# A change to a kernel

A Trainium2 kernel in raw Bass. Each change is traced through the code before it is run; then its result is given, and at the end why.

## The inputs

From the reference program:

~~~python
kernel_name = 'mk_decoder_postln_d2_seqx_r4_229e72'
~~~

The reference program's inputs, by name, type and shape:

~~~text
x: float32 [4, 512, 256]
ctx_1024: float32 [4, 1601, 256]
fside_1xSxS2_0: float32 [1, 512, 1601]
mask_BxS2_if1: int32 [4, 1601]
L0_attn_theta_K: float32 [256, 256]
L0_attn_theta_V: float32 [256, 256]
L0_attn_theta_Q: float32 [256, 256]
L0_attn_W0: float32 [256, 256]
L0_attn_b0: float32 [256]
L0_xattn_W1: float32 [256, 256]
L0_xattn_b1: float32 [256]
L0_xattn_W2: float32 [256, 256]
L0_xattn_b2: float32 [256]
L0_ffn_Wr: float32 [256, 8]
L0_ffn_br: float32 [8]
L0_ffn_Wi: float32 [8, 256, 1024]
L0_ffn_bi: float32 [8, 1024]
L0_ffn_Wg: float32 [8, 256, 1024]
L0_ffn_bg: float32 [8, 1024]
L0_ffn_Wo: float32 [8, 1024, 256]
L0_ffn_bo: float32 [8, 256]
L0_ffn_gamma: float32 [8, 256]
L0_ffn_beta: float32 [8, 256]
L1_attn_w_qkv: float32 [768, 256]
L1_attn_w_out: float32 [256, 256]
L1_xattn_Wq: float32 [256, 256]
L1_xattn_bq: float32 [256]
L1_xattn_Wk: float32 [256, 256]
L1_xattn_bk: float32 [256]
L1_xattn_Wv: float32 [256, 256]
L1_xattn_bv: float32 [256]
L1_xattn_Wo: float32 [256, 256]
L1_xattn_bo: float32 [256]
L1_ffn_ln_gamma: float32 [256]
L1_ffn_ln_beta: float32 [256]
L1_ffn_fc1_q: int32 [256, 1024]
L1_ffn_fc1_scales: float32 [2, 1024]
L1_ffn_fc1_bias: float32 [1024]
L1_ffn_fc2_q: int32 [1024, 256]
L1_ffn_fc2_scales: float32 [8, 256]
L1_ffn_fc2_bias: float32 [256]
~~~

## The kernel

This version passes the check below. Parts that the changes do not touch are left out, as marked.

~~~python
import math
from contextlib import ExitStack
import numpy as np
import concourse.bass as bass
from concourse import mybir
P = 128
B, S, D = 4, 512, 256
T = B * S
NT = T // P
KD = D // P
TPB = S // P
S2 = 1601
NK2 = (S2 + P - 1) // P
F = 1024
NF = F // P
E = 8
# ... lines 17 to 19 left out
F16 = mybir.dt.float16
BF16 = mybir.dt.bfloat16
I32 = mybir.dt.int32
# ... lines 23 to 26 left out
class Norm:
    def __init__(self, ctx, nc, name, X, eps, side=None):
        self.nc, self.X, self.eps = nc, X, eps
        sb = lambda n, s: ctx.enter_context(nc.sbuf_tensor(f"{name}_{n}", s, F32, side=side))
        sem = lambda n: ctx.enter_context(nc.semaphore(f"{name}_{n}"))
# ... lines 32 to 45 left out
    def statistics(self, dve, c, sum_ready, first=0, per=1):
        for t in range(c * TPB, (c + 1) * TPB):
            dve.wait_ge(sum_ready, first + t // per + 1)
# ... lines 49 to 57 left out
    def inverse_deviation(self, pool, c, tiles=None):
        first, end = tiles or (c * TPB, (c + 1) * TPB)
        g = slice(first, end)
        pool.wait_ge(self.mv_ready, end)
# ... lines 62 to 81 left out
    def finish(self, dve, sum_ready, first=0, out=None):
# ... lines 83 to 89 left out
        nc.tensor.matmul(bank, ident, x, start=True, stop=True)
# ... lines 91 to 98 left out
def copy_turned(nc, act, dst, banks, c, turned, copied):
    for h in range(KD):
        act.wait_ge(turned, KD * c + h + 1)
        nc.scalar.activation(dst[:, h, c * S:(c + 1) * S], banks[h][:], ACT.Copy).then_inc(copied, 1)
# ... lines 103 to 105 left out
def phase_ttt(nc, ctx, dram, X, XT, ident, early):
    sb = lambda n, s, dt=F32: ctx.enter_context(nc.sbuf_tensor(f"A_{n}", s, dt))
    sem = lambda n: ctx.enter_context(nc.semaphore(f"A_{n}"))
# ... lines 109 to 126 left out
    loaded, small_loaded, x_loaded = sem("loaded"), sem("small_loaded"), sem("x_loaded")
# ... lines 128 to 163 left out
    with nc.Block() as block:
        @block.sync
        def _(sp):
# ... lines 167 to 176 left out
            sp.dma_start(ident[:], dram["identity"]).then_inc(loaded, 16)
# ... lines 178 to 185 left out
        def _(pe):
            mm = nc.tensor.matmul
# ... lines 188 to 287 left out
            def solve(n):
# ... lines 289 to 294 left out
                mm(banks[2 + n % 2][:, 0:D], YI[:, b, i * P:(i + 1) * P], R[:, n % 2, :], start=True, stop=True).then_inc(u_ready, 1)
# ... lines 296 to 300 left out
            pe.wait_ge(loaded, 16)
# ... lines 302 to 316 left out
        def _(act):
# ... lines 318 to 334 left out
            def place_blocks(b):
                act.wait_ge(cleared, 1)
                act.wait_ge(inv_ready, small_steps - B + b + 1)
                for h, r in enumerate(halves):
                    nc.scalar.activation(full(b, h, h), view(XY[:, b, 1, :])[r], ACT.Copy).then_inc(blocks_placed, 1)
            for n, (m, b) in enumerate(steps):
# ... lines 341 to 344 left out
                nc.scalar.activation(P1[r, n % 4, :], banks[n % 2][r, 0:TPB * HB], ACT.Copy).then_inc(cx_copied, 1)
# ... lines 346 to 350 left out
            for n, (b, i) in enumerate(blocks):
                act.wait_ge(u_ready, n + 1)
                nc.scalar.activation(U[:, b * TPB + i, :], banks[2 + n % 2][:, 0:D], ACT.Copy).then_inc(u_copied, 1)
# ... lines 354 to 469 left out
HALVES = SLOTS // P
TILES = (2 * T + E * (SLOTS - 1)) // SLOTS
COLS = TILES * HALVES
PAIRS = 2 * NT
# ... lines 474 to 476 left out
PIECE = WCOL // PIECES
W_SLOTS = 3
# ... lines 479 to 486 stand in the diff
TABLE_W = max(w.stop for w in TABLE.values())
SPLIT_FROM = 8
# ... lines 489 to 491 left out
RING_SLOTS = 6
PART_SLOTS = 4
# ... lines 494 to 498 left out
class Early:
    def __init__(self, ctx, nc, dram):
        self.nc, self.dram = nc, dram
        sb = lambda n, s, dt=F32: ctx.enter_context(nc.sbuf_tensor(f"early_{n}", s, dt))
        sem = lambda n: ctx.enter_context(nc.semaphore(f"early_{n}"))
        self.G, self.g = sb("G", [P, KD, D]), sb("g", [P, KD])
        self.ctxT, self.bias, self.more = sb("ctxT", [P, 2, S2]), sb("bias", [P, S2]), sb("more", [P, 2, S2])
        self.more_loaded = [sem(f"more_loaded{i}") for i in range(2)]
        self.T_parts, self.q_parts = sb("T_parts", [P, 2, KD, S2], F16), sb("q_parts", [P, 2, KD, S], F16)
        self.T_high, self.T_low, self.asked, self.q_high, self.q_low = (sem(n) for n in ("T_high", "T_low", "asked", "q_high", "q_low"))
        self.w_loaded, self.ctx_loaded, self.bias_loaded = sem("w_loaded"), sem("ctx_loaded"), sem("bias_loaded")
        self.product, self.copied, self.bias_scaled = sem("product"), sem("copied"), sem("bias_scaled")
        self.loaded, self.scaled, self.high, self.low, self.stored = (sem(f"split_{n}") for n in ("loaded", "scaled", "high", "low", "stored"))
    def places(self, W1, W2T, small, W12, free):
# ... lines 513 to 515 left out
        self.parts = free[:, 1, 0:PIECE].bitcast(F16).rearrange("p (a w) -> p a w", a=2)
    def sync(self, sp):
        dram = self.dram
# ... lines 519 to 524 left out
        sp.dma_start(self.bias[:], dram["fside"][0:P]).then_inc(self.bias_loaded, 16)
    def sync_pieces(self, sp, steps_done, steps):
        for n in range(SPLIT_FROM):
            if n:
                sp.wait_ge(self.low, n)
            e, q = divmod(n, PIECES)
            sp.dma_start(self.w, self.dram["w_experts"][e, :, q * PIECE:(q + 1) * PIECE]).then_inc(self.loaded, 16)
# ... lines 532 to 542 left out
    def store(self, sp, n):
        e, q = divmod(n, PIECES)
# ... lines 545 to 556 left out
    def scalar(self, act, banks, kind):
        a = self.nc.scalar.activation
        q = Q_SCALE * float(D) ** -0.5
        for h in range(2):
            act.wait_ge(self.product, 2 * kind + h + 1)
            if kind == 0:
                o = a(self.W12[:, h, :], banks[h][:, 0:D], ACT.Copy)
# ... lines 564 to 570 left out
    def context_high(self, act, k):
        act.wait_ge(self.ctx_loaded, 16 * KD)
        self.nc.scalar.activation(self.T_parts[:, 0, k, :], self.ctxT[:, k, :], ACT.Copy, scale=C_SCALE).then_inc(self.T_high, 1)
# ... lines 574 to 583 left out
    def queries_high(self, act, banks):
        for m in range(KD):
            act.wait_ge(self.asked, m + 1)
            self.nc.scalar.activation(self.q_parts[:, 0, m, :], banks[m][:], ACT.Identity, bias=self.g[:, m:m + 1]).then_inc(self.q_high, 1)
# ... lines 588 to 592 left out
    def scale_bias(self, pool):
        pool.wait_ge(self.bias_loaded, 16)
        self.nc.gpsimd.tensor_scalar(self.bias[:], self.bias[:], S_SCALE, 0.0, ALU.mult, ALU.add).then_inc(self.bias_scaled, 1)
    def piece(self, pool, n, step):
        g = self.nc.gpsimd
        if step == 0:
            pool.wait_ge(self.loaded, 16 * (n + 1))
# ... lines 600 to 608 left out
class Route:
    def __init__(self, ctx, nc, dram, XT):
        self.nc, self.dram, self.XT = nc, dram, XT
        sb = lambda n, s, dt=F32: ctx.enter_context(nc.sbuf_tensor(f"route_{n}", s, dt, side="right"))
        sem = lambda n: ctx.enter_context(nc.semaphore(f"route_{n}"))
# ... lines 614 to 616 left out
        self.loaded, self.x_stored = sem("loaded"), sem("x_stored")
        self.routed, self.logits_ready, self.top_ready = sem("routed"), sem("logits_ready"), sem("top_ready")
        self.index_ready, self.index_known = sem("index_ready"), sem("index_known")
    def sync(self, sp):
        sp.dma_start(self.Wr[:], self.dram["L0_ffn_Wr"]).then_inc(self.loaded, 16)
        sp.dma_start(self.br[:], self.dram["L0_ffn_br"]).then_inc(self.loaded, 16)
        sp.dma_start(self.lanes[:], self.dram["moe_lanes"]).then_inc(self.loaded, 16)
    def tensor(self, pe, c, out, tiles=range(TPB)):
        if c == 0:
            pe.wait_ge(self.loaded, 48)
# ... lines 627 to 631 left out
    def vector(self, dve, c, out, nth=None, first=0, end=TPB):
        v, u, nth, tiles = self.nc.vector, c % 2, c if nth is None else nth, range(first, end)
        dve.wait_ge(self.routed, nth + 1)
        v.tensor_tensor(self.logits[:, u, first:end], out[:, first * E:end * E].rearrange("p (t e) -> p t e", e=E),
                        self.br[:].rearrange("p (a e) -> p a e", a=1).broadcast_to([P, end - first, E]), ALU.add).then_inc(self.logits_ready, 1)
        dve.wait_ge(self.logits_ready, nth + 1)
        for t in tiles:
            v.max(self.top8[:, c * TPB + t, :], self.logits[:, u, t, :]).then_inc(self.top_ready, 1)
        dve.wait_ge(self.top_ready, c * TPB + end)
# ... lines 641 to 644 left out
        dve.wait_ge(self.index_ready, c * TPB + end)
        v.tensor_copy(self.index_f[:, c * TPB + first:c * TPB + end, :], self.index8[:, first:end, 0:2]).then_inc(self.index_known, 1)
# ... lines 647 to 649 left out
        self.first = len(self.jobs)
# ... lines 651 to 671 left out
def phase_cross0(nc, ctx, dram, X, XT, ident, early, route):
    sb = lambda n, s, dt=F32: ctx.enter_context(nc.sbuf_tensor(f"B_{n}", s, dt))
    sem = lambda n: ctx.enter_context(nc.semaphore(f"B_{n}"))
# ... lines 675 to 677 left out
    bias = sb("bias", [P, TPB - 1, S2])
# ... lines 679 to 685 left out
    ring = [ctx.enter_context(nc.psum_tensor(f"B_ring{i}", [P, S], F32)) for i in range(3)]
# ... lines 687 to 689 left out
    last_turned, last_copied = sem("last_turned"), sem("last_copied")
    piece_loaded, w_stored, bias_loaded = sems("piece_loaded", RING_SLOTS), sems("w_stored", PART_SLOTS), sems("bias_loaded", TPB)
# ... lines 692 to 711 left out
    use = {u: r for r, u in enumerate(uses)}
# ... lines 713 to 741 left out
    with nc.Block() as block:
        @block.sync
        def _(sp):
            def load(j):
                job = jobs[j]
                to, signal = place(j), piece_loaded[j % RING_SLOTS]
                if job[0] == "W":
                    e, q = divmod(job[1], PIECES)
                    sp.dma_start(to[:, 0:PIECE], dram["w_experts"][e, :, q * PIECE:(q + 1) * PIECE]).then_inc(signal, 16)
                elif job[0] == "T":
                    sp.dma_start(to, dram["ctxT"][job[1], job[2] * P:(job[2] + 1) * P]).then_inc(signal, 16)
                else:
                    k0, k1 = N_PIECES[job[2]]
                    if k1 < NK2:
                        sp.dma_start(to[:, 0:(k1 - k0) * D].rearrange("p (k d) -> p k d", d=D),
                                     dram["ctx"][job[1], k0 * P:k1 * P].rearrange("(k p) d -> p k d", p=P)).then_inc(signal, 16)
                    else:
                        sp.dma_start(to[0:key_rows(k0), 0:D], dram["ctx"][job[1], k0 * P:S2]).then_inc(signal, 16)
# ... lines 760 to 764 left out
            for j in range(4, len(jobs) + RING_SLOTS):
# ... lines 766 to 771 left out
                if j < 4 + TPB - 1:
                    t = j - 3
                    sp.dma_start(bias[:, t - 1, :], dram["fside"][t * P:(t + 1) * P]).then_inc(bias_loaded[t], 16)
# ... lines 775 to 779 left out
        def _(pe):
            mm = nc.tensor.matmul
            def ring_free(r):
                if r >= 3:
                    pe.wait_ge(ring_high, highs(r - 2))
                    pe.wait_ge(ring_low, lows(r - 2))
                    if routes(r - 2):
                        pe.wait_ge(route.logits_ready, routes(r - 2))
# ... lines 788 to 794 left out
            def scores(n, chunks):
                b, t = divmod(n, TPB)
                if chunks[0] == 0:
                    pe.wait_ge(scores_read, n)
                    if t == 0 and b >= 1:
                        wait_split(pe, pieces.index[("T", b, KD - 1)])
                        pe.wait_ge(ring_low, lows(use[("q", b, KD - 1)] + 1))
                for c in chunks:
                    w = min(S, S2 - c * S)
                    q = 0
                    for k in range(KD):
                        for x, y in ((0, 0), (1, 0), (0, 1)):
                            last = mm(scores_ps[:, c * S:c * S + w], q2_parts[b % 2][:, x, k, t * P:(t + 1) * P],
# ... lines 808 to 811 left out
            def turn_probs(n, g):
                r = use[("p", n, g)]
                ring_free(r)
                for q, kt in enumerate(groups[g]):
                    rows = key_rows(kt)
                    last = nc.tensor.transpose(ring[r % 3][0:rows, q * P:(q + 1) * P], probs[:, n % 2, kt * P:kt * P + rows], ident[:])
                last.then_inc(ring_ready, 1)
            def turn_x(c):
                pe.wait_ge(norm.normed, (c + 1) * TPB)
                for h in range(KD):
                    r = use[("x", c, h)]
                    ring_free(r)
                    for t in range(TPB):
                        last = nc.tensor.transpose(ring[r % 3][:, t * P:(t + 1) * P], X[:, c * TPB + t, h * P:(h + 1) * P], ident[:])
                    last.then_inc(ring_ready, 1)
            def attend(n):
                b, t = divmod(n, TPB)
# ... lines 829 to 832 left out
                pe.wait_ge(ring_low, lows(use[("p", n, 3)] + 1))
                if n >= 2:
                    pe.wait_ge(sum_ready, n - 1)
                for kt in range(NK2):
                    rows = key_rows(kt)
                    for i, (x, y) in enumerate(((0, 0), (1, 0), (0, 1))):
                        last = mm(av_ps[:, n % 2, :], PT[0:rows, n % 2, x, kt, :], N_parts[0:rows, b % 2, y, kt, :],
# ... lines 840 to 843 left out
            for n in range(NT):
                b, t = divmod(n, TPB)
# ... lines 846 to 857 left out
                if t == ROUTE_AT and b >= 1:
                    ring_free(use[("r", b - 1, 0)])
                    pe.wait_ge(ring_high, highs(use[("x", b - 1, KD - 1)] + 1))
                    route.tensor(pe, b - 1, route_ps(b - 1))
                attend(n)
            def turn_last(h, tiles):
                r = use[("x", B - 1, h)]
                for t in tiles:
                    last = nc.tensor.transpose(ring[r % 3][:, t * P:(t + 1) * P], X[:, (B - 1) * TPB + t, h * P:(h + 1) * P], ident[:])
                return last
            pe.wait_ge(norm.normed, NT - 1)
            for h in range(KD):
                ring_free(use[("x", B - 1, h)])
                turn_last(h, range(TPB - 1)).then_inc(last_turned, 1)
            spin(nc, scores_ps[:, 0:S], ident[:], XT[:, 0, 0:S], 1)
            ring_free(use[("r", B - 1, 0)])
            pe.wait_ge(last_copied, 2)
            route.tensor(pe, B - 1, route_ps(B - 1), range(TPB - 1))
            pe.wait_ge(norm.normed, NT)
# ... lines 877 to 882 stand in the diff
            k0, k1 = groups[g][0], groups[g][-1] + 1
            r = key_rows(k1 - 1) if k1 - k0 == 1 else P
            bank = ring[use[("p", n, g)] % 3]
            return PT[0:r, n % 2, a, k0:k1, :], bank[0:r, 0:(k1 - k0) * P].rearrange("p (k c) -> p k c", c=P)
        @block.scalar
        def _(act):
            a = nc.scalar.activation
            def split_high(j):
                i = pieces.weights_before(j)
                if jobs[j][0] == "W":
# ... lines 893 to 895 left out
                    a(w_parts[:, i % PART_SLOTS, 0, :], place(j)[:, 0:PIECE], ACT.Copy, scale=W_SCALE).then_inc(high, 1)
                else:
                    (to_high, _), part = halves(jobs[j])
                    wait_landed(act, j)
                    a(to_high, part(place(j)), ACT.Copy, scale=C_SCALE).then_inc(high, 1)
            def queries(b):
                for m in range(KD):
                    r = use[("q", b, m)]
# ... lines 904 to 906 left out
                    a(q2_parts[b % 2][:, 0, m, :], ring[r % 3][:], ACT.Identity, bias=early.g[:, m:m + 1]).then_inc(ring_high, 1)
            def exponentials(n):
                act.wait_ge(max_ready, n + 1)
                a(probs[:, n % 2, :], probs[:, n % 2, :], ACT.Exp, bias=neg_top[:, n % 2:n % 2 + 1], scale=1.0 / S_SCALE,
                  accum_out=total[:, n % 2:n % 2 + 1]).then_inc(probs_ready, 1)
            def round_probs(n, g):
                act.wait_ge(ring_ready, highs(use[("p", n, g)] + 1))
# ... lines 914 to 917 left out
            def normalize(c):
                act.wait_ge(shift_ready, 2 * (c + 1))
                for t in range(c * TPB, (c + 1) * TPB):
                    a(X[:, t, :], X[:, t, :], ACT.Identity, bias=shift[:, t:t + 1], scale=norm.rstd[:, t:t + 1]).then_inc(norm.normed, 1)
# ... lines 922 to 931 stand in the diff
                    act.wait_ge(ring_ready, highs(r + 1))
                    a(XT[:, h, c * S:(c + 1) * S], ring[r % 3][:], ACT.Copy).then_inc(ring_high, 1)
# ... lines 934 to 937 left out
            for n in range(NT):
                b, t = divmod(n, TPB)
# ... lines 940 to 946 left out
                    queries(b + 1)
                if t == NORM_AT and b >= 1:
# ... lines 949 to 956 stand in the diff
            g = nc.gpsimd
            def split(job):
# ... lines 959 to 970 left out
            def scale_bias(t):
                pool.wait_ge(bias_loaded[t], 16)
                x = bias[:, t - 1, :]
# ... lines 974 to 991 left out
        def _(dve):
# ... lines 993 to 1002 left out
            def queries(b):
                for m in range(KD):
                    r = use[("q", b, m)]
                    dve.wait_ge(ring_high, highs(r + 1))
                    v.scalar_tensor_tensor(q2_parts[b % 2][:, 1, m, :], ring[r % 3][:], early.g[:, m:m + 1], q2_parts[b % 2][:, 0, m, :],
                                           ALU.add, ALU.subtract).then_inc(ring_low, 1)
            def maximum(n):
                t, i = n % TPB, slice(n % 2, n % 2 + 1)
# ... lines 1011 to 1018 left out
            def inverse(n):
                i = slice(n % 2, n % 2 + 1)
# ... lines 1021 to 1024 left out
            def rest_probs(n, g):
                dve.wait_ge(ring_high, highs(use[("p", n, g)] + 1))
# ... lines 1027 to 1036 left out
            for n in range(NT):
                b, t = divmod(n, TPB)
# ... lines 1039 to 1054 left out
                if t == ROUTE_AT and b >= 1:
                    route.vector(dve, b - 1, route_ps(b - 1))
                if n > NT - TPB:
                    norm.statistics_of(dve, n - 1, sum_ready)
# ... lines 1059 to 1075 stand in the diff
        self.dram = dram
        self.y_rows = nc.dram_tensor("y_rows", (PAIRS * P + COLS * P, D), F32, kind="Internal").ap()
        self.scattered = [ctx.enter_context(nc.semaphore(f"carried_scattered{i}")) for i in range(N_SLOTS)]
        self.w_loaded = ctx.enter_context(nc.semaphore("carried_w_loaded"))
    def place(self, ctx, nc):
        sb = lambda n, s, dt=F32: ctx.enter_context(nc.sbuf_tensor(f"carried_{n}", s, dt, side="right"))
        self.N, self.target_i = sb("N", [P, N_SLOTS, D]), sb("target_i", [P, COLS], I32)
        self.share = sb("share", [P, 2, NT])
        self.w, self.tri = sb("w", [P, KD, 3 * D]), sb("tri", [P, 2, P], F16)
# ... lines 1085 to 1087 left out
    def all_scattered(self, eng):
        for i in range(N_SLOTS):
            eng.wait_ge(self.scattered[i], 16 * len(range(i, COLS, N_SLOTS)))
def phase_moe(nc, ctx, held, dram, X, XT, ident, gathered, carried, route):
    sb = lambda n, s, dt=F32: ctx.enter_context(nc.sbuf_tensor(f"C_{n}", s, dt))
    ps = lambda n, s: ctx.enter_context(nc.psum_tensor(f"C_{n}", s, F32))
    sem = lambda n: held.enter_context(nc.semaphore(f"C_{n}"))
    sems = lambda n, k: [sem(f"{n}{i}") for i in range(k)]
    y_rows, scattered, N, target_i = carried.y_rows, carried.scattered, carried.N, carried.target_i
    table, prefix = sb("table", [P, TABLE_W]), sb("prefix", [P, 2, P], F16)
    lists = sb("lists", [P, (P + COLS) * GROUP + PAIRS], F16)
    rows_list = lists[:, 0:P * GROUP].rearrange("p (c n) -> p c n", n=GROUP)
    cols_list = lists[:, P * GROUP:(P + COLS) * GROUP].rearrange("p (c n) -> p c n", n=GROUP)
    codes_list = lists[:, (P + COLS) * GROUP:].rearrange("p (g n) -> p g n", n=GROUP)
    bias = sb("bias", [P, E, 2 * NF])
    const = lambda n: table[:, TABLE[n]]
    top8, index_f, share = route.top8, route.index_f, carried.share
    chosen, mask = sb("chosen", [P, 2, E, NT]), sb("mask", [P, E, NT], F16)
    upto, before = sb("upto", [P, E * NT]), sb("before", [P, E * NT])
    count, more, need, ends, shift = sb("count", [P, E]), sb("more", [P, E, E]), sb("need", [P, E]), sb("ends", [P, E]), sb("shift", [P, E])
    ones = sb("ones", [P, E * NT])
# ... lines 1109 to 1117 stand in the diff
    past, expert, expert_i = sb("past", [P, TILES, E]), sb("expert", [P, TILES]), sb("expert_i", [P, TILES], I32)
    W = sb("W", [P, W_SLOTS, 2, WCOL], F16)
    tail, b_cols = sb("tail", [P, W_SLOTS, 3, D]), sb("b_cols", [P, W_SLOTS, 2 * NF])
    xs = sb("xs", [P, X_SLOTS, HALVES, D])
    x_high, x_low = sb("x_high", [P, 2, KD, SLOTS], F16), sb("x_low", [P, 2, KD, SLOTS], F16)
    gelu, gate, h = (sb(n, [P, 2, 2, SLOTS]) for n in ("gelu", "gate", "h"))
    h_high, h_low = sb("h_high", [P, 2, NF, SLOTS], F16), sb("h_low", [P, 2, NF, SLOTS], F16)
# ... lines 1125 to 1127 left out
    small_ps = ps("small", [P, S])
    prefix_ps, total_ps = (small_ps[:, i * P:(i + 1) * P] for i in range(1, 3))
    found_ps = small_ps[:, 3 * P:3 * P + 2 * COLS]
# ... lines 1131 to 1137 stand in the diff
    in_col_ready, rows_known, difference_ready = sem("in_col_ready"), sem("rows_known"), sem("difference_ready")
    source_ready, target_ready, expert_ready, share_ready = sem("source_ready"), sem("target_ready"), sem("expert_ready"), sem("share_ready")
    w_loaded, tail_loaded = sems("w_loaded", W_SLOTS), sems("tail_loaded", W_SLOTS)
# ... lines 1141 to 1143 left out
    y2_ready, base_ready, r_ready = sem("y2_ready"), sem("base_ready"), sem("r_ready")
    stats_ready, mv_ready, ve_ready, rstd_ready = sem("stats_ready"), sem("mv_ready"), sem("ve_ready"), sem("rstd_ready")
    n_ready, g_ready, b_ready = sem("n_ready"), sem("g_ready"), sem("b_ready")
# ... lines 1147 to 1154 stand in the diff
                u = s % W_SLOTS
                e = sp.value_load(expert_i[0:1, s:s + 1], min_val=0, max_val=E - 1)
# ... lines 1157 to 1164 left out
                sp.dma_start(b_cols[:, u], bias[:, ds(e, 1), :].rearrange("p e j -> p (e j)")).then_inc(tail_loaded[u], 16)
            carried.load_weights(sp)
        @block.tensor
# ... lines 1168 to 1174 stand in the diff
            mm(prefix_ps, prefix[:, 0, :], flat, start=True, stop=True).then_inc(counted, 1)
            spin(nc, y_ps[0][:].rearrange("p a s -> p (a s)"), ident[:], XT[:, 0, 0:S], 7)
            pe.wait_ge(part_ready, 1)
# ... lines 1178 to 1186 stand in the diff
                if s >= 1:
                    pe.wait_ge(x_low_ready, s)
# ... lines 1189 to 1192 left out
            def first(s, j):
# ... lines 1194 to 1199 left out
                for i in range(2):
                    parts = [(k, a, x) for k in range(KD) for a, x in ((0, x_high), (0, x_low), (1, x_high))]
                    for q, (k, a, x) in enumerate(parts):
                        at_w = (i * KD + k) * F + j * P
                        last = mm(y_ps[n % Y_BANKS][:, i, :], W[:, u, a, at_w:at_w + P], x[:, s % 2, k, :],
                                  start=(q == 0), stop=(q == len(parts) - 1))
                last.then_inc(y_ready, 1)
            def second(s, q):
# ... lines 1208 to 1210 left out
                for j in range(NF):
# ... lines 1212 to 1214 left out
                    for i, (hp, a) in enumerate(((h_high, 0), (h_high, 1), (h_low, 0))):
                        last = mm(y2_ps[q][:], hp[:, s % 2, j, q * P:(q + 1) * P], W[:, u, a, at_w:at_w + D],
# ... lines 1217 to 1220 left out
            for s in range(TILES + 1):
                if s < TILES:
                    first(s, 0)
                    first(s, 1)
                if s >= 1:
                    second(s - 1, 0)
                if s < TILES:
                    first(s, 2)
# ... lines 1229 to 1232 left out
                if s < TILES:
                    for j in range(3, NF):
                        first(s, j)
        @block.scalar
        def _(act):
            act.wait_ge(in_col_ready, 1)
            nc.scalar.activation(found[:, :, 0], in_col[:], ACT.Copy, scale=const("part")).then_inc(part_ready, 1)
            act.wait_ge(difference_ready, 1)
            nc.scalar.activation(share[:, 1, :], share[:, 1, :], ACT.Exp).then_inc(exp_ready, 1)
            def round_x(s):
# ... lines 1243 to 1245 left out
                nc.scalar.activation(x_high[:, s % 2], xT_ps[:], ACT.Copy).then_inc(x_high_ready, 1)
            def gates(s, j):
                n, u = s * NF + j, s % W_SLOTS
                pair, i = divmod(n, 2)
# ... lines 1250 to 1254 left out
                nc.scalar.activation(gelu[:, pair % 2, i, :], y_ps[n % Y_BANKS][:, 0, :], ACT.Gelu, bias=b_cols[:, u, j:j + 1],
                                     scale=1.0 / W_SCALE).then_inc(gelu_ready, 1)
                nc.scalar.activation(gate[:, pair % 2, i, :], y_ps[n % Y_BANKS][:, 1, :], ACT.Tanh, bias=b_cols[:, u, NF + j:NF + j + 1],
                                     scale=0.5 / W_SCALE).then_inc(gate_ready, 1)
            def round_h(s, q):
# ... lines 1260 to 1263 left out
                nc.scalar.activation(h_high[:, s % 2, 2 * q:2 * q + 2, :], h[:, pair % 2], ACT.Copy).then_inc(h_high_ready, 1)
# ... lines 1265 to 1283 left out
        def _(pool):
            g = nc.gpsimd
            g.memset(neg_half[:], -0.5).then_inc(const_ready, 1)
            g.memset(eps[:], 1e-12).then_inc(const_ready, 1)
            g.memset(ones[:], 1.0).then_inc(const_ready, 1)
            pool.wait_ge(const_ready, 3)
            def gather(s):
                if s == 0:
                    pool.wait_ge(route.x_stored, 16 * B)
# ... lines 1293 to 1332 left out
        def _(dve):
            v = nc.vector
            wide = lambda ap, *shape: ap.broadcast_to([P, *shape])
# ... lines 1336 to 1341 left out
            dve.wait_ge(route.index_known, B + 1)
            for k in range(2):
                done(v.tensor_tensor(chosen[:, k], wide(route.lanes[:].rearrange("p (e a) -> p e a", a=1), E, NT),
# ... lines 1345 to 1352 stand in the diff
            settled()
            done(v.tensor_tensor(before[:], upto[:], total_ps, ALU.subtract))
            settled()
            upto_e, before_e = (x[:].rearrange("p (e t) -> p e t", t=NT) for x in (upto, before))
# ... lines 1357 to 1362 stand in the diff
            done(v.tensor_reduce(need[:], more[:], AX_X, ALU.add))
            settled()
            done(v.tensor_tensor_scan(ends[:], need[:], ones[:, 0:E], 0.0, ALU.add, ALU.mult))
            settled()
            done(v.tensor_tensor(need[:], ends[:], need[:], ALU.subtract))
            done(v.tensor_tensor(past[:], wide(const("tiles").rearrange("p (s a) -> p s a", a=1), TILES, E),
                                 wide(ends[:].rearrange("p (a e) -> p a e", a=1), TILES, E), ALU.is_ge))
            settled()
            done(v.scalar_tensor_tensor(shift[:], need[:], float(SLOTS), before_e[:, :, 0], ALU.mult, ALU.subtract))
# ... lines 1372 to 1377 stand in the diff
                done(v.tensor_tensor(at_k[:, k], chosen[:, k], at[:], ALU.mult))
            settled()
            done(v.tensor_reduce(slot[:].rearrange("p (k t) -> p k t", k=2), at_k[:].rearrange("p k e t -> p k t e"), AX_X, ALU.add))
            settled()
            done(v.tensor_copy(slot_i[:], slot[:]))
            settled()
            done(v.tensor_scalar(col_row_i[:, 0], slot_i[:], 7, None, ALU.arith_shift_right))
            done(v.tensor_scalar(col_row_i[:, 1], slot_i[:], P - 1, None, ALU.bitwise_and))
# ... lines 1386 to 1399 stand in the diff
            settled()
            done(v.scalar_tensor_tensor(source[:], code[:], float(P), found_ps[:, 0:COLS], ALU.mult, ALU.add))
# ... lines 1402 to 1405 left out
            done(v.tensor_scalar(empty[:], found_ps[:, COLS:], 0.0, None, ALU.is_equal))
# ... lines 1407 to 1491 left out
        self.loaded, self.early, self.stored = loaded, early, stored
# ... lines 1493 to 1495 left out
        sb = lambda n, s, dt=F32: ctx.enter_context(nc.sbuf_tensor(f"{name}_{n}", s, dt))
# ... lines 1497 to 1513 left out
        for sem, count in self.stored:
# ... lines 1515 to 1523 left out
class Heads:
# ... lines 1525 to 1542 left out
        self.ring = 18
        sb = lambda n, s, dt=F32: ctx.enter_context(nc.sbuf_tensor(f"{name}_{n}", s, dt))
        ps = lambda n, s, dt=F32: ctx.enter_context(nc.psum_tensor(f"{name}_{n}", s, dt))
        sem = lambda n: ctx.enter_context(nc.semaphore(f"{name}_{n}"))
# ... lines 1547 to 1604 left out
        through = [item for item in self.walk() if item[0] in "MBRT"]
# ... lines 1606 to 1621 left out
        last = max(k for k in range(self.n_scores) if k % self.ring == i)
# ... lines 1623 to 1642 left out
    def maxima_of(self, pe, n, m):
        g, i, p, qt, c = self.max_parts(m)
        slot = g % self.slots
        if i == 0:
            pe.wait_ge(self.places.loaded[slot], self.turn_of(g) * self.places.loads)
        if n >= 2:
            pe.wait_ge(self.read, n - 1)
        bank, k0 = self.max_ps[n % 2], c * (self.cw - 1)
# ... lines 1651 to 1675 left out
    def scores_of(self, pe, s):
        g, first, w = self.op_parts(s)
# ... lines 1678 to 1690 left out
    def bias_scores(self, pe, s):
        g, first, w = self.op_parts(s)
# ... lines 1693 to 1737 left out
    def copy_sums(self, act, g):
# ... lines 1739 to 1741 left out
        self.nc.scalar.activation(self.av[:], self.av_ps[:], ACT.Copy).then_inc(self.av_copied, 1)
# ... lines 1743 to 1745 left out
        before = self.tiles_before(g, i + w - 1)
# ... lines 1747 to 1777 left out
    def copy_rows(self, dve, n, g):
# ... lines 1779 to 1781 left out
        self.nc.vector.tensor_copy(self.neg_rows[:, g % 2, :], self.max_ps[n % 2][0:STRIPS * 2 * TPB, 0, 0:P // 2].bitcast(F16)).then_inc(self.read, 1)
    def divide(self, dve, n, g):
# ... lines 1784 to 1788 left out
        v.tensor_tensor(self.ATT[:, :, g * STRIPS * DH:(g + 1) * STRIPS * DH].rearrange("p t (u d) -> p t u d", d=DH), token[:, :, :, 0:DH],
                        self.inv[:].rearrange("p t (u a) -> p t u a", a=1).broadcast_to([P, TPB, STRIPS, DH]), ALU.mult).then_inc(self.read, 1)
# ... lines 1791 to 1803 left out
class OutProjection:
    def __init__(self, ctx, nc, name, X, XT, ATT, ident, WoT, bias, side=None):
        self.nc, self.X, self.XT, self.ATT, self.ident, self.WoT, self.bias, self.name = nc, X, XT, ATT, ident, WoT, bias, name
        sem = lambda n: ctx.enter_context(nc.semaphore(f"{name}_{n}"))
        sb = lambda n, shape: ctx.enter_context(nc.sbuf_tensor(f"{name}_{n}", shape, F32, side=side))
        self.norm = Norm(ctx, nc, f"{name}_norm", X, LN_EPS, side)
        self.loaded, self.turned, self.copied = sem("loaded"), sem("turned"), sem("copied")
# ... lines 1811 to 1813 left out
        if bias is not None:
            self.bo, self.bv = sb("bo", [P, D]), sb("bv", [P, KD])
            self.shift_ready, self.bias_ready, self.based = sem("shift_ready"), sem("bias_ready"), sem("based")
# ... lines 1817 to 1820 left out
    def sync(self, sp):
        sp.dma_start(self.W[:], self.WoT.rearrange("(k p) d -> p k d", p=P)).then_inc(self.loaded, 16)
        if self.bias is not None:
            bo, bv = self.bias
            sp.dma_start(self.bo[:], bo.partition_broadcast(P)).then_inc(self.loaded, 16)
            sp.dma_start(self.bv[:], bv).then_inc(self.loaded, 16)
# ... lines 1827 to 1835 left out
    def shift(self, pe):
        pe.wait_ge(self.loaded, self.need)
# ... lines 1838 to 1840 left out
    def project(self, pe, c):
        pe.wait_ge(self.copied, KD * (c + 1))
        if c == 0:
            pe.wait_ge(self.loaded, self.need)
            if self.bias is not None:
                pe.wait_ge(self.bias_ready, 1)
# ... lines 1847 to 1877 left out
    def shifted(self, dve):
        dve.wait_ge(self.shift_ready, 1)
        self.nc.vector.tensor_tensor(self.bo[:], self.out_ps[0][:, 0, :], self.bo[:], ALU.add).then_inc(self.bias_ready, 1)
    def base(self, pool, c):
        pool.wait_ge(self.bias_ready, 1)
        x = self.X[:, c * TPB:(c + 1) * TPB, :]
        self.nc.gpsimd.tensor_tensor(x, x, self.bo[:].rearrange("p (a d) -> p a d", a=1).broadcast_to([P, TPB, D]), ALU.add).then_inc(self.based, 1)
# ... lines 1885 to 1899 left out
class FeedForwardWeights:
    def __init__(self, ctx, nc, dram, XT, dst, loaded, stored):
        self.nc, self.dst, self.loaded, self.stored = nc, dst, loaded, stored
        sem = lambda n: ctx.enter_context(nc.semaphore(f"W_{n}"))
        self.src = ((dram["L1_ffn_fc2_q"], dram["L1_ffn_fc2_scales"]), (dram["L1_ffn_fc1_q"], dram["L1_ffn_fc1_scales"]))
        self.q, self.w = XT[:, 0, :], XT[:, 1, :]
        self.parts = ctx.enter_context(nc.sbuf_tensor("W_parts", [P, 2, KD * F], F16, side="right"))
        self.shifted, self.scaled, self.high, self.low = (sem(n) for n in ("shifted", "scaled", "high", "low"))
    def load(self, pool, i):
# ... lines 1909 to 1912 left out
        pool.dma_start(self.q.bitcast(I32).rearrange("p (k f) -> p k f", f=width), q.rearrange("(k p) f -> p k f", p=P)).then_inc(self.loaded, 16)
        pool.dma_start(self.w.rearrange("p (k f) -> p k f", f=width), scales.partition_broadcast(P)).then_inc(self.loaded, 16)
    def split(self, pool, i):
        g = self.nc.gpsimd
        pool.wait_ge(self.loaded, 32 * (i + 1))
        g.tensor_scalar(self.q, self.q.bitcast(I32), -128.0, 1.0, ALU.add, ALU.mult).then_inc(self.shifted, 1)
# ... lines 1919 to 1941 left out
class LastStart:
    def __init__(self, ctx, nc, dram, X, XT, ATT, ident, weights):
        sb = lambda n, s, dt=F32: ctx.enter_context(nc.sbuf_tensor(f"F_{n}", s, dt, side="right"))
        sem = lambda n: ctx.enter_context(nc.semaphore(f"F_{n}"))
        self.nc, self.dram, self.X, self.XT, self.ATT, self.ident, self.weights = nc, dram, X, XT, ATT, ident, weights
        self.after = OutProjection(ctx, nc, "Eo", X, XT, ATT, ident, dram["cross_WoT"], (dram["bo"], dram["bv"]), "right")
# ... lines 1948 to 1953 left out
        self.after.turn_ps = [banks[0][:, h, :] for h in range(KD)]
        self.after.out_ps = [banks[1][:, i, :].rearrange("p (q d) -> p q d", d=D) for i in range(2)]
# ... lines 1956 to 1969 left out
    def tensor(self, pe, item):
# ... lines 1971 to 1975 left out
        if kind == "project":
            j = at[0]
            pe.wait_ge(self.after.copied, KD * (2 * j // TPB + 1))
            pe.wait_ge(self.after.bias_ready, 1)
# ... lines 1980 to 1996 left out
        v, after = self.nc.vector, self.after
# ... lines 1998 to 2032 left out
        after, norm_in = self.after, self.norm_in
# ... lines 2034 to 2074 left out
def phase_self(nc, ctx, dram, X, XT, ident, ATT, carried, loaded):
    qd, kd = (nc.dram_tensor(f"D_{n}", (3, UNITS, DH, S), F16, kind="Internal").ap() for n in ("qd", "kd"))
# ... lines 2077 to 2082 left out
    with ExitStack() as own:
        sb = lambda n, s, dt=F32: own.enter_context(nc.sbuf_tensor(f"D_{n}", s, dt))
        sem = lambda n: own.enter_context(nc.semaphore(f"D_{n}"))
# ... lines 2086 to 2103 left out
        with nc.Block(no_gpsimd_drain=True) as block:
# ... lines 2105 to 2123 left out
            def _(pe):
                mm = nc.tensor.matmul
# ... lines 2126 to 2155 left out
            def _(act):
                def high(b, n):
# ... lines 2158 to 2160 left out
                    nc.scalar.activation(parts[:, n, 0, :], banks[n][:], ACT.Copy, scale=factor[items[n][0]]).then_inc(high_ready[n], 1)
# ... lines 2162 to 2168 left out
                nc.scalar.activation(w_high[:], w[:], ACT.Copy, scale=W_SCALE).then_inc(w_high_ready, 1)
# ... lines 2170 to 2244 left out
def phase_cross1(nc, ctx, last, dram, X, XT, ident, ATT, weight_parts, loaded, weights_moved):
    qd = nc.dram_tensor("E_qd", (2 * 3, UNITS, DH // 2, S), F16, kind="Internal").ap()
    kd = nc.dram_tensor("E_kd", (2 * 3, UNITS, DH // 2, S2), F16, kind="Internal").ap()
# ... lines 2248 to 2269 left out
    with ExitStack() as own:
        sb = lambda n, s, dt=F32: own.enter_context(nc.sbuf_tensor(f"E_{n}", s, dt))
        sem = lambda n: own.enter_context(nc.semaphore(f"E_{n}"))
# ... lines 2273 to 2283 left out
        after = OutProjection(own, nc, "Do", X, XT, ATT, ident, dram["self_WoT"], None)
# ... lines 2285 to 2297 left out
        with nc.Block(no_gpsimd_drain=True) as block:
            @block.sync
            def _(sp):
# ... lines 2301 to 2325 left out
                def store(p):
                    b, n, c0, w = part_of(p)
                    if n is not None:
                        sp.wait_ge(row_ready, n + 1)
                        sp.dma_start(mask_rows[b, :, :, c0:c0 + w], mask_row[:, n % 2:n % 2 + 1, 0:w].broadcast_to([1, 2, w])).then_inc(row_stored[n % 2], 16)
                    sp.wait_ge(low_ready, p + 1)
                    dst, first, last = (qd, slice(2, 6), slice(0, 2)) if n is None else (kd, slice(0, 4), slice(4, 6))
# ... lines 2333 to 2346 left out
            def _(pe):
                mm = nc.tensor.matmul
# ... lines 2349 to 2389 left out
            def _(act):
# ... lines 2391 to 2399 left out
                def row(n):
# ... lines 2401 to 2404 left out
                    nc.scalar.activation(mask_row[:, n % 2, 0:w], keep[0:1, n % 2, 0:w], ACT.Copy, bias=-MASK, scale=MASK / SCALE).then_inc(row_ready, 1)
# ... lines 2406 to 2444 left out
            def _(dve):
# ... lines 2446 to 2455 left out
                for n in range(ITEMS):
                    b, kn, c0, w = part_of(n)
                    bias = bq if kn is None else bk
# ... lines 2459 to 2494 left out
def phase_last(nc, ctx, dram, X, XT, ident, ATT, weight_parts, out, start):
    sb = lambda n, s, dt=F32: ctx.enter_context(nc.sbuf_tensor(f"F_{n}", s, dt))
    ps = lambda n, s: ctx.enter_context(nc.psum_tensor(f"F_{n}", s, F32))
    sem = lambda n: ctx.enter_context(nc.semaphore(f"F_{n}"))
# ... lines 2499 to 2502 left out
    after, norm_in, gamma, beta, HT, HT_parts = start.after, start.norm_in, start.gamma, start.beta, start.HT, start.HT_parts
# ... lines 2504 to 2513 left out
    with nc.Block() as block:
# ... lines 2515 to 2525 left out
        def _(pe):
            mm = nc.tensor.matmul
# ... lines 2528 to 2575 left out
        def _(act):
            def turn(c):
                for h in range(KD):
# ... lines 2579 to 2581 left out
                    nc.scalar.activation(HT[:, c % 2, h, :], turn_ps[h][:], ACT.Identity,
                                         bias=beta[:, h:h + 1], scale=gamma[:, h:h + 1]).then_inc(copied, 1)
                act.wait_ge(copied, KD * (c + 1))
                nc.scalar.copy(HT_parts[:, c, 0], HT[:, c % 2]).then_inc(ht_high, 1)
            def sigmoid(n):
# ... lines 2587 to 2589 left out
                nc.scalar.activation(sig[:, n % 2, :], y1_ps[n % 2][:], ACT.Sigmoid, bias=b1[:, n % NF:n % NF + 1]).then_inc(sig_ready, 1)
# ... lines 2591 to 2693 left out
def lay_out(a, columns):
# ... lines 2695 to 2713 left out
    moe_table = np.concatenate([np.broadcast_to(parts[n], (P, w.stop - w.start)) for n, w in TABLE.items()], axis=1).astype(np.float32)
    moe_lists = np.tile(np.concatenate([np.repeat(np.arange(P), GROUP), np.repeat(np.arange(COLS), GROUP), np.arange(PAIRS) + 1]), (P, 1)).astype(np.float16)
    moe_prefix = np.stack([i < j, np.ones((P, P), bool)], axis=1).astype(np.float16)
# ... lines 2717 to 2753 left out
def build_program(nc, dram, out):
    with ExitStack() as ctx:
        X = ctx.enter_context(nc.sbuf_tensor("X", [P, NT, D], F32))
        XT = ctx.enter_context(nc.sbuf_tensor("XT", [P, KD, T], F32))
# ... lines 2758 to 2762 left out
        self_loaded, cross_loaded = ([ctx.enter_context(nc.semaphore(f"{name}_loaded{i}")) for i in range(slots)] for name, slots in (("Dh", 4), ("Eh", 3)))
        weights_moved = [ctx.enter_context(nc.semaphore(f"W_{n}")) for n in ("loaded", "stored")]
        carried = Carried(ctx, nc, dram)
        routed = ExitStack()
        route = Route(routed, nc, dram, XT)
# ... lines 2768 to 2798 left out
    arrays, dram = {}, {}
# ... lines 2800 to 2802 left out
        dram[name] = nc.dram_tensor(f"in_{name}_dram", v.shape, mybir.dt.from_np(v.dtype), kind="ExternalInput").ap()
# ... lines 2804 to 2807 left out
~~~

## The check

Each version is built for the chip and then run in the instruction-level simulator with its race detector on. The run must end, and the outputs must be finite and agree with the reference within bounds. A version can fail by a data race, a semaphore race, a deadlock, NaN or inf, wrong values, a read of memory that it has not written, or a refusal by the build. The simulator fills memory that was never written with NaN and refuses most reads of bytes that still belong to an earlier tile.

## Change 1, to the kernel above

~~~diff
--- before.py
+++ after.py
@@ -479,8 +479,10 @@
 X_SLOTS = 4
 N_SLOTS = 4
 Y_BANKS = 4
-GROUP = 8
-ROW_GROUPS = PAIRS // GROUP
+GROUP = 2
+SETS = PAIRS // GROUP
+ROW_GROUPS = 4
+ROW_SETS = SETS // ROW_GROUPS
 TABLE = {}
 for _name, _width in (("steps", E), ("tiles", TILES), ("part", 1), ("spare", COLS)):
     TABLE[_name] = slice(sum(w.stop - w.start for w in TABLE.values()), sum(w.stop - w.start for w in TABLE.values()) + _width)
@@ -877,6 +879,7 @@
             for h in range(KD):
                 turn_last(h, [TPB - 1]).then_inc(last_turned, 1)
             pe.wait_ge(last_copied, 4)
+            pe.wait_ge(route.logits_ready, B)
             route.tensor(pe, B - 1, route_ps(B - 1), [TPB - 1])
             spin(nc, scores_ps[:, 0:S], ident[:], XT[:, 0, 0:S], 1)
         def prob_group(n, g, a):
@@ -922,10 +925,10 @@
             def store_rows(c):
                 act.wait_ge(norm.normed, (c + 1) * TPB)
                 act.dma_start(dram["x_rows"][c * S:(c + 1) * S].rearrange("(t p) d -> p t d", p=P), X[:, c * TPB:(c + 1) * TPB, :]).then_inc(route.x_stored, 16)
-            def turned_last(n, first, end):
-                r = use[("x", B - 1, 0)]
-                act.wait_ge(last_turned, 2 * n + 1)
-                a(XT[:, 0, (B - 1) * S + first * P:(B - 1) * S + end * P], ring[r % 3][:, first * P:end * P], ACT.Copy).then_inc(last_copied, 1)
+            def turned_last(h, n, first, end):
+                r = use[("x", B - 1, h)]
+                act.wait_ge(last_turned, 2 * n + h + 1)
+                a(XT[:, h, (B - 1) * S + first * P:(B - 1) * S + end * P], ring[r % 3][:, first * P:end * P], ACT.Copy).then_inc(last_copied, 1)
             def turned_x(c):
                 for h in range(KD):
                     r = use[("x", c, h)]
@@ -949,8 +952,9 @@
                     normalize(b - 1)
                 if t == TURN_AT and b >= 1:
                     turned_x(b - 1)
-            turned_last(0, 0, TPB - 1)
-            turned_last(1, TPB - 1, TPB)
+            turned_last(0, 0, 0, TPB - 1)
+            for h in range(KD):
+                turned_last(h, 1, TPB - 1, TPB)
             store_rows(B - 1)
         @block.gpsimd
         def _(pool):
@@ -1059,17 +1063,14 @@
             dve.wait_ge(norm.rstd_ready, B)
             for t in range(NT - TPB, NT - 1):
                 norm.normalize_of(dve, t)
-            def turned_last(n, first, end):
-                r = use[("x", B - 1, KD - 1)]
-                dve.wait_ge(last_turned, 2 * n + 2)
-                v.tensor_copy(XT[:, KD - 1, (B - 1) * S + first * P:(B - 1) * S + end * P], ring[r % 3][:, first * P:end * P]).then_inc(last_copied, 1)
             add(NT - 1)
             norm.statistics_of(dve, NT - 1, sum_ready)
-            turned_last(0, 0, TPB - 1)
+            r = use[("x", B - 1, KD - 1)]
+            dve.wait_ge(last_turned, 2)
+            v.tensor_copy(XT[:, KD - 1, (B - 1) * S:NT * P - P], ring[r % 3][:, 0:S - P]).then_inc(last_copied, 1)
             dve.wait_ge(norm.rstd_ready, B + 1)
             norm.normalize_of(dve, NT - 1)
             route.vector(dve, B - 1, route_ps(B - 1), B - 1, 0, TPB - 1)
-            turned_last(1, TPB - 1, TPB)
             route.vector(dve, B - 1, route_ps(B - 1), B, TPB - 1, TPB)
 class Carried:
     def __init__(self, ctx, nc, dram):
@@ -1109,9 +1110,9 @@
     at, at_k = sb("at", [P, E, NT]), sb("at_k", [P, 2, E, NT])
     slot = sb("slot", [P, PAIRS])
     slot_i = sb("slot_i", [P, PAIRS], I32)
-    col_row_i, col_row = sb("col_row_i", [P, 2, PAIRS], I32), sb("col_row", [P, 2, ROW_GROUPS, GROUP], F16)
-    in_row, in_col = sb("in_row", [P, ROW_GROUPS, P, GROUP], F16), sb("in_col", [P, ROW_GROUPS, COLS, GROUP], F16)
-    found = sb("found", [P, ROW_GROUPS, 2, COLS, GROUP], F16)
+    col_row_i, col_row = sb("col_row_i", [P, 2, PAIRS], I32), sb("col_row", [P, 2, SETS, GROUP], F16)
+    in_row, in_col = sb("in_row", [P, SETS, P, GROUP], F16), sb("in_col", [P, SETS, COLS, GROUP], F16)
+    found = sb("found", [P, SETS, 2, COLS, GROUP], F16)
     code, empty = sb("code", [P, COLS]), sb("empty", [P, COLS])
     source, target = sb("source", [P, COLS]), sb("target", [P, COLS])
     source_i = sb("source_i", [P, COLS], I32)
@@ -1131,7 +1132,8 @@
     y_ps = [ps(f"y{i}", [P, 2, SLOTS]) for i in range(Y_BANKS)]
     xT_ps = ps("xT", [P, KD, SLOTS])
     y2_ps = [ps(f"y2{i}", [P, D]) for i in range(HALVES)]
-    loaded, bias_ready, const_ready = sem("loaded"), sem("bias_ready"), sem("const_ready")
+    prefix_loaded, table_loaded, bias_loaded, lists_loaded = (sem(f"{n}_loaded") for n in ("prefix", "table", "bias", "lists"))
+    bias_ready, const_ready = sem("bias_ready"), sem("const_ready")
     r_step, exp_ready, mask_ready, part_ready = sem("r_step"), sem("exp_ready"), sem("mask_ready"), sem("part_ready")
     counted, in_row_ready, found_ready = sem("counted"), sem("in_row_ready"), sem("found_ready")
     found_coded = sem("found_coded")
@@ -1147,8 +1149,8 @@
     with nc.Block(no_gpsimd_drain=True) as block:
         @block.sync
         def _(sp):
-            for t, n in ((prefix, "moe_prefix"), (table, "moe_table"), (bias, "moe_bias"), (lists, "moe_lists")):
-                sp.dma_start(t[:], dram[n]).then_inc(loaded, 16)
+            for t, n, signal in ((prefix, "moe_prefix", prefix_loaded), (table, "moe_table", table_loaded), (bias, "moe_bias", bias_loaded), (lists, "moe_lists", lists_loaded)):
+                sp.dma_start(t[:], dram[n]).then_inc(signal, 16)
             sp.wait_ge(expert_ready, 1)
             sp.wait_ge(bias_ready, 1)
             for s in range(TILES):
@@ -1168,7 +1170,7 @@
         def _(pe):
             mm = nc.tensor.matmul
             spin(nc, y_ps[0][:].rearrange("p a s -> p (a s)"), ident[:], XT[:, 0, 0:S], 1)
-            pe.wait_ge(loaded, 64)
+            pe.wait_ge(prefix_loaded, 16)
             pe.wait_ge(mask_ready, 1)
             flat = mask[:].rearrange("p e t -> p (e t)")
             mm(total_ps, prefix[:, 1, :], flat, start=True, stop=True)
@@ -1178,9 +1180,9 @@
             pe.wait_ge(found_coded, 1)
             for g in range(ROW_GROUPS):
                 pe.wait_ge(in_row_ready, g + 1)
-                for n in range(GROUP):
-                    last = mm(found_ps, in_row[:, g, :, n], found[:, g].rearrange("p a c n -> p (a c) n")[:, :, n],
-                              start=(g == 0 and n == 0), stop=(g == ROW_GROUPS - 1 and n == GROUP - 1))
+                for n in range(g * PAIRS // ROW_GROUPS, (g + 1) * PAIRS // ROW_GROUPS):
+                    q, i = divmod(n, GROUP)
+                    last = mm(found_ps, in_row[:, q, :, i], found[:, q].rearrange("p a c n -> p (a c) n")[:, :, i], start=(n == 0), stop=(n == PAIRS - 1))
             last.then_inc(found_ready, 1)
             def turn(s):
                 pe.wait_ge(gathered[s % X_SLOTS], 16 * HALVES * (s // X_SLOTS + 1))
@@ -1345,8 +1347,6 @@
                                      wide(index_f[:, :, k].rearrange("p (a t) -> p a t", a=1), E, NT), ALU.is_equal))
             settled()
             v.tensor_tensor(mask[:], chosen[:, 0], chosen[:, 1], ALU.add).then_inc(mask_ready, 1)
-            dve.wait_ge(loaded, 64)
-            v.tensor_scalar(bias[:, :, NF:], bias[:, :, NF:], 0.5, None, ALU.mult).then_inc(bias_ready, 1)
             dve.wait_ge(const_ready, 3)
             dve.wait_ge(counted, 1)
             done(v.tensor_tensor_scan(upto[:], total_ps, ones[:], 0.0, ALU.add, ALU.mult))
@@ -1357,6 +1357,7 @@
             done(v.tensor_tensor(count[:], upto_e[:, :, NT - 1], before_e[:, :, 0], ALU.subtract))
             done(v.tensor_tensor(at[:].rearrange("p e t -> p (e t)"), prefix_ps, before[:], ALU.add))
             settled()
+            dve.wait_ge(table_loaded, 16)
             done(v.tensor_tensor(more[:], wide(count[:].rearrange("p (e a) -> p e a", a=1), E, E),
                                  wide(const("steps").rearrange("p (a j) -> p a j", a=1), E, E), ALU.is_gt))
             settled()
@@ -1372,6 +1373,8 @@
             done(v.tensor_reduce(expert[:], past[:], AX_X, ALU.add))
             settled()
             v.tensor_scalar(expert_i[:], expert[:], float(E - 1), None, ALU.min).then_inc(expert_ready, 1)
+            dve.wait_ge(bias_loaded, 16)
+            v.tensor_scalar(bias[:, :, NF:], bias[:, :, NF:], 0.5, None, ALU.mult).then_inc(bias_ready, 1)
             done(v.tensor_tensor(at[:], at[:], wide(shift[:].rearrange("p (e a) -> p e a", a=1), E, NT), ALU.add))
             settled()
             for k in range(2):
@@ -1386,14 +1389,17 @@
             settled()
             v.tensor_copy(col_row[:].rearrange("p i g n -> p i (g n)"), col_row_i[:]).then_inc(rows_known, 1)
             dve.wait_ge(rows_known, 1)
-            by_group = lambda x, c: x.rearrange("p g (a n) -> p g a n", a=1).broadcast_to([P, ROW_GROUPS, c, GROUP])
-            v.tensor_tensor(in_col[:], cols_list.rearrange("p (a c) n -> p a c n", a=1).broadcast_to([P, ROW_GROUPS, COLS, GROUP]),
+            dve.wait_ge(lists_loaded, 16)
+            by_group = lambda x, c: x.rearrange("p g (a n) -> p g a n", a=1).broadcast_to([P, SETS, c, GROUP])
+            v.tensor_tensor(in_col[:], cols_list.rearrange("p (a c) n -> p a c n", a=1).broadcast_to([P, SETS, COLS, GROUP]),
                             by_group(col_row[:, 0], COLS), ALU.is_equal).then_inc(in_col_ready, 1)
             for g in range(ROW_GROUPS):
                 if g == 2:
                     dve.wait_ge(in_col_ready, 1)
                     v.tensor_tensor(found[:, :, 1], in_col[:], by_group(codes_list, COLS), ALU.mult).then_inc(found_coded, 1)
-                v.tensor_tensor(in_row[:, g], rows_list, wide(col_row[:, 1, g].rearrange("p (a n) -> p a n", a=1), P, GROUP),
+                q = slice(g * ROW_SETS, (g + 1) * ROW_SETS)
+                v.tensor_tensor(in_row[:, q], rows_list.rearrange("p (a c) n -> p a c n", a=1).broadcast_to([P, ROW_SETS, P, GROUP]),
+                                col_row[:, 1, q].rearrange("p g (a n) -> p g a n", a=1).broadcast_to([P, ROW_SETS, P, GROUP]),
                                 ALU.is_equal).then_inc(in_row_ready, 1)
             dve.wait_ge(found_ready, 1)
             done(v.tensor_scalar(code[:], found_ps[:, COLS:], -1.0, 0.0, ALU.add, ALU.max))
~~~

### Trace

1. Hunks in order:
   - Constants: `GROUP` 8 to 2, new `SETS`, `ROW_GROUPS = 4`, new `ROW_SETS`.
   - PE, cross phase: a wait on `route.logits_ready` before the last `route.tensor`.
   - ACT: `turned_last` gains `h`; ACT now also copies the last tile of h=1, and its calls change to match.
   - DVE: the helper is removed, one copy of 384 columns stays, and the second copy goes.
   - MoE buffers: `col_row`, `in_row`, `in_col`, `found` are reshaped by `SETS`.
   - Semaphores: `loaded` is split into four, and the sync loop signals each.
   - PE, MoE: waits on `prefix_loaded` only; the `found_ps` loop is reindexed.
   - DVE, MoE: the bias scaling moves later; waits on table, bias and lists; `in_row` is written by four sets.

2. Constants. PAIRS = 2*16 = 32, so SETS = 16, ROW_GROUPS = 4 and ROW_SETS = 4. Before, ROW_GROUPS was 32//8 = 4, so `in_row_ready` still counts to 4. T = 2048 and E = 8. `in_row` held 4*128*8 = 4096 fp16 and now holds 16*128*2 = 4096. `in_col` and `found` keep 32*COLS and 64*COLS elements. `lists` shrinks. No space sum is needed.

3. `last_turned`. PE increments after h=0 (1) and h=1 (2) of tiles 0..2, then 3 and 4 for tile 3. ACT's first call waits 2*0+0+1 = 1. Its next calls wait 2+0+1 = 3 and 2+1+1 = 4. DVE waits 2. Each threshold matches the bank read next.

4. `last_copied` has two writers. Could ACT's later increments meet PE's `wait_ge(last_copied, 2)` in place of DVE's? ACT's second copy needs `last_turned` 3, which PE makes only after passing the wait for 2. The value 2 is therefore exactly one ACT plus one DVE increment. The value 4 adds ACT's two. No other increment can substitute.

5. Ranges. DVE writes XT[:, 1, 1536:1920] (NT*P-P = 2048-128) from ring columns 0:384. ACT writes 1536+384 = 1920 to 2048 for h=0 and h=1. Together they cover 512 columns of each h. The PE read for tile 3 follows `last_copied` 4, so both of ACT's copies have completed.

6. PSUM banks. PE writes tile 3 of h=0, then of h=1. ACT reads the h=0 bank at 3 while PE may be writing the h=1 bank; these are separate ring entries. ACT reads the h=1 bank only at 4, after the PE write completed. DVE's earlier read of that bank is inside the wait for 2. The order is closed on all three engines.

7. Route bank. DVE formerly ran its second turned copy after the first `route.vector`, so `last_copied` 4 implied that the logits read was over. That implication is gone: can PE write the route bank for tile 3 while DVE reads tiles 0..2? The Trainium skill (PSUM page) says two engines in one bank and quadrant collide even at disjoint columns. The new line `pe.wait_ge(route.logits_ready, B)` answers it. Chunks 0..2 give 3 increments and `route.vector(..., B - 1, 0, TPB - 1)` gives the fourth on completion. The fifth needs `routed` B+1, which PE produces only later. The wait names one increment and covers the read.

8. Deadlock over that wait. The DVE path to increment 4 is: `last_turned` 2, copy, `rstd_ready` B+1, normalize NT-1, `routed` B. PE's first partial `route.tensor` supplies `routed` and precedes the new wait; `normed` NT comes from DVE before its route call. ACT's waits for 3 and 4 rest on PE steps before the new wait, and `store_rows` needs `normed` 16 only. No cycle forms.

9. Loads. Each of four DMAs owns a semaphore and every printed waiter asks for the full 16. The skill's DMA page says only the full increment means that all data landed.
   - `prefix`: PE waits 16, then uses `prefix[:, 1]` and `prefix[:, 0]`.
   - `table`: DVE waits before `const("steps")`; `const("tiles")` follows on DVE.
   - ACT reads `const("part")` after `in_col_ready` 1, which DVE raises after its table wait. That chain orders the DMA before the ACT read.
   - `lists`: DVE waits before `cols_list`, and `codes_list` and `rows_list` are read after that.
   - `bias`: DVE waits 16, scales, then raises `bias_ready`; sync waits for `expert_ready` and `bias_ready` before reading it.
   Unseen lines might name `loaded`; nothing printed in this phase does.

10. The moved scaling. It reads and writes only `bias[:, :, NF:]`, and uses neither `done` nor `settled`, so the step counting of the neighbours is unchanged. `expert` was settled before `expert_i`, and the next `at` update reads `shift`, whose `done` precedes that same `settled()`. No hazard enters.

11. Shapes in DVE. `in_col` is [P,16,COLS,2]; `cols_list` is [P,COLS,2] widened by a leading step 0, and `by_group(col_row[:, 0])` is [P,16,1,2] widened. `codes_list` has 32 elements as [P,16,2]. `in_row[:, q]` is [P,4,128,2], with `rows_list` and `col_row[:, 1, q]` widened to it. That is partition plus three free dimensions, fitting the skill's three 3-D patterns for tensor_tensor. For g=0 q is 0:4, for g=2 it is 8:12, for g=3 it is 12:16. All 16 sets are written.

12. Host list. `np.repeat(np.arange(P), GROUP)` and the columns list follow `GROUP`, and codes are 1..32 in pair order. The tensor width is (128+COLS)*2+32 on both sides. Pair n sits at set n//2, lane n%2, which agrees with the flat copy into `col_row`.

13. PE loop. For g=0 n runs 0..7, so q is 0..3; for g=2 n is 16..23, q 8..11; for g=3 n is 24..31, q 12..15. Each lies inside the sets announced by `in_row_ready` g+1. `start` is true only at n=0 and `stop` at n=31, so 32 products accumulate once each. The stationary operand is 128 columns at step 2, the moving one 2*COLS at step 2; both are fp16 in SBUF. `found[:, :, 0]` is covered by `part_ready`, `found[:, :, 1]` by `found_coded`. DVE raises `found_coded` before in_row 2 and waits on nothing from PE there, so PE starting late cannot block it. DVE's later `in_row` writes touch sets that PE is not reading.

14. Weighing. Three extra semaphores are the only growth, and their total cannot be formed from the printed lines. The riskiest new access is the tile-3 route matmul into the bank DVE reads; `pe.wait_ge(route.logits_ready, B)` orders it. The second is ACT reading `const("part")` without its own load wait, which the DVE chain orders. No fault is found, so the forecast is that the version should pass.

Verdict before the run: it passes the check (chance of passing: 90 in 100).

### Result

The version passed the check. It also gave the right result on a Trainium2 chip.

## Why change 1 passed

A near version failed with a data race:

~~~text
PsumBankConflict: PSUM bank conflict (core 0): PE WRITE(B_ring0) and the earlier DVE READ(B_ring0) both use PSUM bank 4, partitions 0-31, and nothing orders them: the earlier instruction is DVE instruction #446 and engine PE is only synchronized with DVE instructions through #445.
Prior Instruction I-4526 : DVE TensorTensor wait:S[route_routed]>=4 out=[dt.float32@route_logits_set+32:[[64, 128], [1, 24]]] in=[dt.float32@B_ring0_set:[[512, 128], [1, 24]], dt.float32@route_br_set:[[8, 128], [0, 3], [1, 8]]] op=AluOpType.add  update:S[route_logits_ready]++1
[cut]
~~~

From that version to this one:

~~~diff
--- before.py
+++ after.py
@@ -880,4 +880,5 @@
                 turn_last(h, [TPB - 1]).then_inc(last_turned, 1)
             pe.wait_ge(last_copied, 4)
+            pe.wait_ge(route.logits_ready, B)
             route.tensor(pe, B - 1, route_ps(B - 1), [TPB - 1])
             spin(nc, scores_ps[:, 0:S], ident[:], XT[:, 0, 0:S], 1)
~~~

The weak place is the last part of the cross phase. PE's final `route.tensor(pe, B - 1, route_ps(B - 1), [TPB - 1])` writes the bank from which DVE still reads the logits of the first three tiles. In the kernel before the change, DVE made its second `turned_last` copy after that read, so `pe.wait_ge(last_copied, 4)` also proved the read was over. The change gives that copy to ACT. The value 4 now says nothing about DVE's read, and the added `pe.wait_ge(route.logits_ready, B)` restores the order. With B = 4, three calls for earlier chunks give 3, and the fourth increment is made by this very read.

The near version lacks only that line. Its message names the DVE add of 24 columns (three tiles of E = 8) that waits on `route_routed` at 4, against a PE write of `B_ring0` in bank 4. PE was synchronized only through the DVE instruction before it, #445. The PE instruction is not printed; it is likely the last `route.tensor`. The deciding rule is in the message and on the Trainium skill's PSUM page: two engines on one bank and quadrant must be ordered, whatever columns they use.

The trace in hindsight. The forecast was right. Step 7 decided it: it saw that removing DVE's second copy took an ordering away, counted `logits_ready` as 3 + 1 = 4, and tied that value to the read of tiles 0 to 2. The near version's message confirms the hazard. Step 8 showed that the new wait closes no cycle, and the finished run agrees. Steps 9 and 14 rested partly on left-out lines: other users of `loaded`, and the semaphore total after three more. The passing build and run settle both for this program.

To carry over. When a copy moves from one engine to another, list what the old engine had finished before its increment; any PSUM read that only this increment ordered needs another ordering, such as its own wait, before another engine writes that bank and quadrant, even at other columns.
